# A change to a kernel

A Trainium2 kernel in Tile for eight cores. Each change is traced through the code before it is run; then its result is given, and at the end why.

## The reference

~~~python
import numpy as np
import jax
import jax.numpy as jnp
def _softmax(x, axis=-1):
    return jax.nn.softmax(x, axis=axis)
def _gelu(x):
    return jax.nn.gelu(x, approximate=True)
def _silu(x):
    return jax.nn.silu(x)
def _sigmoid(x):
    return jax.nn.sigmoid(x)
def _layernorm(x, axis=-1, eps=1e-05):
    m = jnp.mean(x, axis=axis, keepdims=True)
    v = jnp.var(x, axis=axis, keepdims=True)
    return (x - m) / jnp.sqrt(v + eps)
def _scatter_add(tgt, idx, src, axis=0):
    return tgt.at[idx].add(src)
def _segment_sum(src, seg, n):
    return jax.ops.segment_sum(src, seg, n)
kernel_name = 'mk_cond_resid_d1_seqx_r8_198ce9'
def setup_float32(seed: int=0):
    np.random.seed(seed)
    _w = jnp.asarray
    def _rec_inputs():
        import jax
        import jax.numpy as jnp
        _rk = jax.random.key(0)
        x = 7.22e-05 + 1 * jax.random.normal(jax.random.fold_in(_rk, 1), (32, 128, 128), jnp.float32)
        _lenS = 128 - jax.random.randint(jax.random.fold_in(_rk, 7), (32,), 0, max(1, 128 // 4) + 1, jnp.int32)
        _lenS2 = 128 - jax.random.randint(jax.random.fold_in(_rk, 8), (32,), 0, max(1, 128 // 4) + 1, jnp.int32)
        cond_8 = -0.104238 + 1.01173 * jax.random.normal(jax.random.fold_in(_rk, 11), (32, 8), jnp.float32)
        return (x, cond_8)
    x, cond_8 = _rec_inputs()
    def _L0_cond_setup():
        import jax, jax.numpy as jnp
        import numpy as np
        TOP_K = 2
        NUM_MOE_LAYERS = 12
        def _gemma_mlp(x, gate_w, up_w, down_w):
            g = jnp.einsum('bsh,hi->bsi', x, gate_w)
            u = jnp.einsum('bsh,hi->bsi', x, up_w)
            return jnp.einsum('bsi,ih->bsh', jax.nn.gelu(g, approximate=True) * u, down_w)
        key = jax.random.key(0)
        ks = jax.random.split(key, 8)
        B, S, H, I, E = (32, 32, 128, 512, 8)
        std = 0.02
        return {'x': jax.random.normal(ks[0], (B, S, H), jnp.float32), 'router_logits': jax.random.normal(ks[1], (B, E), jnp.float32), 'skill_gate': jax.random.normal(ks[2], (E, H, I), jnp.float32) * std, 'skill_up': jax.random.normal(ks[3], (E, H, I), jnp.float32) * std, 'skill_down': jax.random.normal(ks[4], (E, I, H), jnp.float32) * std, 'shared_gate': jax.random.normal(ks[5], (H, I), jnp.float32) * std, 'shared_up': jax.random.normal(ks[6], (H, I), jnp.float32) * std, 'shared_down': jax.random.normal(ks[7], (I, H), jnp.float32) * std}
    _L0_cond_all = _L0_cond_setup()
    _L0_cond_in = {k: v for k, v in _L0_cond_all.items() if k in ('skill_gate', 'skill_up', 'skill_down', 'shared_gate', 'shared_up', 'shared_down')}
    del _L0_cond_all
    return {'x': x, 'cond_8': cond_8, 'L0_cond_skill_gate': _L0_cond_in['skill_gate'], 'L0_cond_skill_up': _L0_cond_in['skill_up'], 'L0_cond_skill_down': _L0_cond_in['skill_down'], 'L0_cond_shared_gate': _L0_cond_in['shared_gate'], 'L0_cond_shared_up': _L0_cond_in['shared_up'], 'L0_cond_shared_down': _L0_cond_in['shared_down']}
def reference_float32(x, cond_8, L0_cond_skill_gate, L0_cond_skill_up, L0_cond_skill_down, L0_cond_shared_gate, L0_cond_shared_up, L0_cond_shared_down):
    import jax
    import jax.numpy as jnp
    def _L0_cond_ref(x, router_logits, skill_gate, skill_up, skill_down, shared_gate, shared_up, shared_down):
        import jax, jax.numpy as jnp
        import numpy as np
        TOP_K = 2
        NUM_MOE_LAYERS = 12
        def _gemma_mlp(x, gate_w, up_w, down_w):
            g = jnp.einsum('bsh,hi->bsi', x, gate_w)
            u = jnp.einsum('bsh,hi->bsi', x, up_w)
            return jnp.einsum('bsi,ih->bsh', jax.nn.gelu(g, approximate=True) * u, down_w)
        B = x.shape[0]
        E = skill_gate.shape[0]
        rw = jax.nn.softmax(router_logits.astype(jnp.float32), axis=-1)
        w, sel = jax.lax.top_k(rw, TOP_K)
        w = w / w.sum(axis=-1, keepdims=True)
        w = w.astype(x.dtype)
        scale = 1.0 / NUM_MOE_LAYERS
        w = scale * w + (1.0 - scale) * jax.lax.stop_gradient(w)
        dense_w = jnp.zeros((B, E), x.dtype).at[jnp.arange(B)[:, None], sel].add(w)
        def step(acc, params):
            g, u, d, we = params
            return (acc + we[:, None, None] * _gemma_mlp(x, g, u, d), None)
        out, _ = jax.lax.scan(step, jnp.zeros_like(x), (skill_gate, skill_up, skill_down, dense_w.T))
        out = out + _gemma_mlp(x, shared_gate, shared_up, shared_down)
        return out
    x = x + _L0_cond_ref(x, cond_8, L0_cond_skill_gate, L0_cond_skill_up, L0_cond_skill_down, L0_cond_shared_gate, L0_cond_shared_up, L0_cond_shared_down)
    return x
_drawn_inputs = setup_float32
def setup_float32(seed=0):
    import zlib
    import numpy as np
    out = dict(_drawn_inputs(seed))
    spreads = {}
    factors = {'cond_8': 7.115,
     'L0_cond_skill_gate': 6.409,
     'L0_cond_skill_up': 6.323,
     'L0_cond_skill_down': 6.326,
     'L0_cond_shared_gate': 4.734,
     'L0_cond_shared_up': 4.652,
     'L0_cond_shared_down': 4.649}
    for name, (base, spread) in spreads.items():
        noise = np.random.default_rng([zlib.crc32(name.encode()), seed]).standard_normal(out[name].shape)
        drawn = base * np.exp(spread * noise) if base else spread * noise
        out[name] = jnp.asarray(drawn.astype(out[name].dtype))
    for name, factor in factors.items():
        out[name] = (out[name] * factor).astype(out[name].dtype)
    return out
def setup_inputs():
    return {k: jnp.asarray(v).astype(jnp.bfloat16) for k, v in setup_float32(0).items()}
def reference(**inputs):
    out = reference_float32(**{k: v.astype(jnp.float32) for k, v in inputs.items()})
    return jax.tree.map(lambda v: v.astype(jnp.bfloat16), out)
~~~

## The kernel

This version passes the check below.

~~~python
from concourse import mybir, bass
from concourse.libnrt import PhysicalAddress, logical_to_physical_core_id
from concourse.kernels.custom_comms.operand import get_peer_info
from concourse.masks import make_identity
PAIR = ("core_a", "core_b")
E = mybir.EngineType
BF = mybir.dt.bfloat16
F32 = mybir.dt.float32
I32 = mybir.dt.int32
U32 = mybir.dt.uint32
ACTF = mybir.ActivationFunctionType
ALU = mybir.AluOpType
def input_shard_spec():
    return {
        "x": (PAIR, None, None),
        "cond_8": (PAIR, None),
        "L0_cond_skill_gate": (None, None, "hbm"),
        "L0_cond_skill_up": (None, None, "hbm"),
        "L0_cond_skill_down": (None, "hbm", None),
        "L0_cond_shared_gate": (None, "hbm"),
        "L0_cond_shared_up": (None, "hbm"),
        "L0_cond_shared_down": ("hbm", None),
    }
def _address(arm, rank):
    base = arm.logical - arm.logical % 8
    return PhysicalAddress.from_phys(
        logical_to_physical_core_id(base + rank, arm.node_id_4), arm.node_id_4
    )
def _route(arm, rank):
    p = get_peer_info(arm.pa, _address(arm, rank))
    return dict(pid=p.peer_pid, routing_id=p.peer_routing_id, dma_engine_mask=p.peer_dma_mask)
def _engines(src_pa, dst_pa):
    return get_peer_info(src_pa, dst_pa).peer_dma_mask.bit_count()
def kernel(tc, ins, outs):
    nc = tc.nc
    out = outs[0]
    x, cond = ins["x"], ins["cond_8"]
    with (
        tc.sbuf_pool(name="sb", bufs=1) as pool,
        tc.sbuf_pool(name="act", bufs=6) as apool,
        tc.psum_pool(name="psg", bufs=2) as gpool,
        tc.psum_pool(name="psu", bufs=3) as upool,
        tc.psum_pool(name="acc", bufs=1) as cpool,
    ):
        xn = pool.tile([128, 1024], BF, name="xn")
        ident = pool.tile([128, 128], BF, name="ident")
        cb = pool.tile([8, 8], BF, name="cb")
        sg = pool.tile([128, 256], BF, name="sg")
        su = pool.tile([128, 256], BF, name="su")
        sd = pool.tile([128, 2, 128], BF, name="sd")
        wgu = pool.tile([128, 2, 8 * 256], BF, name="wgu")
        wd = pool.tile([128, 8 * 256], BF, name="wd")
        sgu = {b: pool.tile([128, 2, 256], BF, name=f"sgu{b}") for b in range(1, 8)}
        sdn = {b: pool.tile([128, 256], BF, name=f"sdn{b}") for b in range(8)}
        xT = pool.tile([128, 2, 512], BF, name="xT")
        xw = pool.tile([128, 2, 2, 512], BF, name="xw")
        mx = pool.tile([8, 8], BF, name="mx")
        mi = pool.tile([8, 8], U32, name="mi")
        place = pool.tile([8, 12], BF, name="place")
        vals = pool.tile([8, 4], BF, name="vals")
        spread = pool.tile([8, 4, 12], BF, name="spread")
        ones = pool.tile([8, 128], BF, name="ones")
        dd = pool.tile([128, 8], F32, name="dd")
        th = pool.tile([128, 8], F32, name="th")
        wts = pool.tile([128, 16], F32, name="wts")
        offs = pool.tile([128, 16], I32, name="offs")
        junk = pool.tile([128, 512], BF, name="junk")
        jact = pool.tile([128, 1], F32, name="jact")
        part = [pool.tile([128, 128], BF, name=f"part{i}") for i in range(4)]
        recv = [pool.tile([128, 128], BF, name=f"recv{i}") for i in range(4)]
        ys = [pool.tile([128, 128], BF, name=f"y{i}") for i in range(4)]
        gat = [pool.tile([64, 8, 2, 128], BF, name=f"gat{i}") for i in range(4)]
        nc.sync.dma_start(
            out=xn[:].rearrange("p (g f) -> p g f", g=2),
            in_=x.rearrange("b s h -> (b s h)").rearrange("(g p f) -> p g f", g=2, p=128),
        )
        nc.sync.dma_start(out=cb[:], in_=cond[:, :])
        nc.sync.dma_start(out=sg[:], in_=ins["L0_cond_shared_gate"][:, :])
        nc.sync.dma_start(out=su[:], in_=ins["L0_cond_shared_up"][:, :])
        Wv = wgu[:].rearrange("p g (e f) -> p g e f", e=8)
        for e in (slice(0, 2), slice(2, 4), slice(4, 6), slice(6, 8)):
            nc.sync.dma_start(out=Wv[:, 0, e], in_=ins["L0_cond_skill_gate"][e].rearrange("e h i -> h e i"))
        nc.sync.dma_start(
            out=sd[:], in_=ins["L0_cond_shared_down"].rearrange("(p c) h -> p c h", c=2)
        )
        nc.sync.dma_start(out=Wv[:, 1], in_=ins["L0_cond_skill_up"].rearrange("e h i -> h e i"))
        nc.sync.dma_start(
            out=wd[:].rearrange("p (e f) -> p e f", e=8),
            in_=ins["L0_cond_skill_down"].rearrange("e (p c) h -> p e (c h)", c=2),
        )
        nc.vector.memset(junk[:], 0.0)
        make_identity(nc, ident[:])
        nc.scalar.activation(jact[:], junk[:, 0:1], ACTF.Gelu_apprx_tanh)
        own_p = nc.tensor.partition_id() & 1
        accP = cpool.tile([128, 512], F32, name="accP")
        accO = [cpool.tile([128, 256], F32, name=f"accO{i}") for i in range(2)]
        def own_acc(i):
            return (accP, 0) if i == 3 else (accO[i % 2], i // 2 * 128)
        with tc.collective(
            replica_groups=[list(range(8))],
            shared_outs=[t[:] for t in recv + gat],
            sems=8,
        ) as cc, tc.manual_schedule(engines={E.PE, E.DVE, E.Activation, E.Pool}):
            jp = gpool.tile([128, 512], F32, name="g")
            for _ in range(5):
                nc.tensor.matmul(jp[:, 0:512], lhsT=junk[:, 0:128], rhs=junk[:], start=True, stop=True)
            xps = [upool.tile([128, 512], F32, name="u"), accP]
            for s in range(2):
                xv = xps[s][:].rearrange("h (b o p e) -> h e o b p", b=4, o=2, e=2)
                g = 1 - own_p if s == 0 else own_p
                for j in range(4):
                    nc.tensor.matmul(
                        xv[:, j // 2, j % 2], lhsT=xn[:, bass.ds(g * 512 + j * 128, 128)], rhs=ident[:],
                        start=True, stop=True,
                    )
            nc.vector.memset(ones[:], 1.0)
            nc.vector.tensor_copy(place[:, 0:8], ident[0:8, 0:8])
            nc.vector.tensor_copy(place[:, 8:12], ident[0:8, 0:4])
            nc.vector.max(out=mx[:], in_=cb[:])
            nc.vector.max_index(out=mi[:], in_max=mx[:], in_values=cb[:])
            nc.vector.tensor_copy(vals[:, 2:4], mx[:, 0:2])
            nc.vector.tensor_scalar(vals[:, 0:2], mi[:, 0:2], 256, None, op0=ALU.mult)
            nc.vector.tensor_tensor(
                out=spread[:], in0=place[:].unsqueeze(1).to_broadcast([8, 4, 12]),
                in1=vals[:].unsqueeze(2).to_broadcast([8, 4, 12]), op=ALU.mult,
            )
            routes = accO[0]
            nc.tensor.matmul(
                routes[:, 0:32].rearrange("p (v b) -> p v b", v=4), lhsT=ones[:],
                rhs=spread[:, :, bass.ds((1 - own_p) * 4, 8)], start=True, stop=True,
            )
            for i in range(2):
                nc.scalar.copy(xT[:, 0, i * 256:(i + 1) * 256], xps[0][:, i * 256:(i + 1) * 256])
            nc.vector.tensor_copy(offs[:], routes[:, 0:16])
            nc.vector.tensor_copy(dd[:], routes[:, 16:24])
            nc.vector.tensor_tensor(out=dd[:], in0=dd[:], in1=routes[:, 24:32], op=ALU.subtract)
            nc.vector.tensor_copy(xT[:, 1, 0:256], xps[1][:, 0:256])
            def scale_x(s, ks):
                for k in ks:
                    nc.gpsimd.tensor_tensor(
                        out=xw[:, s, k, :].rearrange("h (b t) -> h b t", b=4),
                        in0=xT[:, s, :].rearrange("h (b t) -> h b t", b=4),
                        in1=wts[:, k * 8 + s * 4:k * 8 + (s + 1) * 4].unsqueeze(2).to_broadcast([128, 4, 128]),
                        op=ALU.mult,
                    )
            def offsets(engine, first, end):
                _, vals = nc.values_load_multi_w_load_instructions(
                    offs[0:1, first:end], engines=[engine], min_val=0, max_val=7 * 256,
                    skip_runtime_bounds_check_because="an index that max_index finds among 8 columns, times 256",
                )
                return list(vals)
            off_v, off_g, off_a, off_p = {}, {}, {}, {}
            by_act, by_dve, by_pool = (nc.scalar.copy, off_a), (nc.vector.tensor_copy, off_v), (nc.gpsimd.tensor_copy, off_g)
            def fetch_gu(b, by):
                copy, off = by
                copy(sgu[b][:], wgu[:, :, bass.ds(off[b], 256)])
            def fetch_part(b, by, which):
                copy, off = by
                copy(sgu[b][:, which], wgu[:, which, bass.ds(off[b], 256)])
            def fetch_down(b, by):
                copy, off = by
                copy(sdn[b][:], wd[:, bass.ds(off[b], 256)])
            def gate_up(b, k, which, c):
                if k == 0 or b == 0:
                    return wgu[:, which, c:][:, bass.ds(off_p[b, k], 128, 2)]
                return sgu[b][:, which, c:256:2]
            def down_w(b, k, c):
                if k == 0 or b == 1:
                    return wd[:, c * 128:][:, bass.ds(off_p[b, k], 128)]
                return sdn[b][:, c * 128:(c + 1) * 128]
            started = set()
            def down(bank, lo, n, lhsT, rhs, stop=False):
                nc.tensor.matmul(
                    bank[:, lo:lo + n], lhsT=lhsT, rhs=rhs, start=bank.name not in started, stop=stop,
                    skip_group_check=True,
                )
                started.add(bank.name)
            units = [("s", 0, 0, 0, 256), ("s", 0, 0, 256, 256), ("s", 0, 1, 0, 512)]
            units += [("s", 1, c, 0, 512) for c in range(2)]
            ALL = ((0, 0), (1, 0), (0, 1), (1, 1))
            units += [("r", s, b, ALL) for s, b in ((0, 0), (0, 1), (0, 2), (1, 0), (0, 3), (1, 1))]
            units += [("r", 1, 2, ((k, 0), (k, 1))) for k in range(2)]
            units += [("r", 1, 3, ((k, 0), (k, 1))) for k in range(2)]
            hs = {}
            def weigh():
                nc.scalar.activation(th[:], dd[:], ACTF.Tanh, scale=0.5)
                nc.vector.tensor_scalar(wts[:, 0:8], th[:], 0.5, 0.5, op0=ALU.mult, op1=ALU.add)
                nc.vector.tensor_scalar(wts[:, 8:16], th[:], -0.5, 0.5, op0=ALU.mult, op1=ALU.add)
            acts = {}
            def products(u, which, dst, fill):
                kind, s, i = u[:3]
                if kind == "s":
                    t0, width = u[3:]
                    nc.tensor.matmul(
                        dst[:, 0:width], lhsT=(sg, su)[which][:, i:256:2], rhs=xT[:, s, t0:t0 + width],
                        start=True, stop=True,
                    )
                    return width
                t = slice(i * 128, (i + 1) * 128)
                for q, (k, c) in enumerate(u[3]):
                    nc.tensor.matmul(
                        dst[:, q * 128:(q + 1) * 128], lhsT=gate_up(s * 4 + i, k, which, c),
                        rhs=xw[:, s, k, t] if which else xT[:, s, t], start=True, stop=True,
                    )
                    if fill:
                        for each in fill.pop(0):
                            each()
                return 128 * len(u[3])
            def gate_stage(u, fill):
                gp = gpool.tile([128, 512], F32, name="g")
                width = products(u, 0, gp, fill)
                a = apool.tile([128, 512], BF, name="a")
                nc.scalar.activation(a[:, 0:width], gp[:, 0:width], ACTF.Gelu_apprx_tanh)
                acts[u] = a
            def mult_stage(u, fill):
                up = upool.tile([128, 512], F32, name="u")
                width = products(u, 1, up, fill)
                h = apool.tile([128, 512], BF, name="h")
                nc.vector.tensor_tensor(
                    out=h[:, 0:width], in0=up[:, 0:width], in1=acts.pop(u)[:, 0:width], op=ALU.mult
                )
                hs[u] = h
            def up_stage(u, fill=(), between=()):
                fill = list(fill)
                gate_stage(u, fill)
                for each in between:
                    each()
                mult_stage(u, fill)
            def shared_down(u, tokens=range(4)):
                _, s, i, t0, width = u
                h = hs[u]
                for q in range(width // 128):
                    if t0 // 128 + q in tokens:
                        bank, lo = (accP, t0 + q * 128) if s == 0 else own_acc(q)
                        yield lambda bank=bank, lo=lo, q=q: down(bank, lo, 128, h[:, q * 128:(q + 1) * 128], sd[:, i, :])
            def down_stage(u):
                kind, s, i = u[:3]
                if kind == "s":
                    for each in shared_down(u):
                        each()
                    return
                h = hs.pop(u)
                b = s * 4 + i
                bank, lo = (accP, i * 128) if s == 0 else own_acc(i)
                order = list(enumerate(u[3]))
                if s == 0:
                    order.sort(key=lambda each: each[1])
                for q, (k, c) in order:
                    last = k == 1 and c == 1 and (s == 0 and i == 3 or s == 1 and i > 0)
                    down(bank, lo, 128, h[:, q * 128:(q + 1) * 128], down_w(b, k, c), stop=last)
                if s == 0:
                    nc.scalar.copy(part[i][:], bank[:, lo:lo + 128])
            def add_shared(i):
                started.discard(accP.name)
                for u in S[3:]:
                    for each in shared_down(u, (i,)):
                        each()
            def add_residual(i):
                bank, lo = own_acc(i)
                down(bank, lo, 128, xT[:, 1, i * 128:(i + 1) * 128], ident[:])
            def add_recv(i):
                bank, lo = own_acc(i)
                down(bank, lo, 128, ident[:], recv[i][:])
            def pull(i, copy):
                bank, lo = own_acc(i)
                copy(ys[i][:], bank[:, lo:lo + 128])
            def pull_sum(i):
                bank, lo = own_acc(i)
                nc.vector.tensor_tensor(out=ys[i][:], in0=bank[:, lo:lo + 128], in1=recv[i][:], op=ALU.add)
            def home(arm, i):
                r = arm.logical % 8
                for o in range(2):
                    cc.remote_dma(
                        gat[i][:, r, o, :], ys[i][o * 64:(o + 1) * 64, :], remote_sem=cc.sems[4 + i], **_route(arm, 0)
                    )
            def to_peer(arm, p):
                to = _route(arm, arm.logical % 8 ^ 1)
                cc.remote_dma(recv[p][:], part[p][:], remote_sem=cc.sems[p], **to)
                return to["dma_engine_mask"].bit_count()
            act, dve = nc.scalar.copy, nc.vector.tensor_copy
            S, R, O, H = units[:5], units[5:11], units[11:13], units[13:]
            up_stage(S[0], between=[weigh])
            up_stage(S[1])
            nc.scalar.copy(xT[:, 1, 256:512], xps[1][:, 256:512])
            scale_x(0, (0, 1))
            scale_x(1, (0, 1))
            off_g.update(zip(range(2, 8), offsets(E.Pool, 10, 16)))
            for j, v in enumerate(offsets(E.PE, 0, 10)):
                off_p[j % 8, j // 8] = v
            up_stage(S[2])
            off_v.update(zip(range(2, 5), offsets(E.DVE, 10, 13)))
            off_a.update(zip(range(2), offsets(E.Activation, 8, 10)))
            down_stage(S[0])
            up_stage(S[3])
            up_stage(S[4])
            fetch_gu(2, by_dve)
            fetch_gu(5, by_pool)
            fetch_down(2, by_pool)
            fetch_gu(6, by_pool)
            for each in shared_down(S[1]):
                each()
            fetch_part(1, by_act, 0)
            add_residual(0)
            up_stage(R[0], fill=[
                (lambda: add_residual(1),), (lambda: add_residual(2),), *((each,) for each in shared_down(S[2])),
            ])
            fetch_part(1, by_act, 1)
            fetch_gu(4, by_dve)
            up_stage(R[1], fill=[
                (), *((each,) for each in shared_down(S[3], range(3))), (),
                *((each,) for each in shared_down(S[4], range(3))),
            ])
            fetch_gu(3, by_dve)
            fetch_down(0, by_act)
            up_stage(R[2])
            down_stage(R[0])
            up_stage(R[3])
            down_stage(R[1])
            for arm in tc.SwitchCoreId([E.Pool], n=128):
                for p in range(2):
                    k = to_peer(arm, p)
            for p in range(4):
                cc.wait_inc(cc.sems[p], k, acquire=[recv[p][:]])
            fetch_down(4, by_pool)
            fetch_gu(7, by_pool)
            fetch_down(3, by_pool)
            for b in range(5, 8):
                fetch_down(b, by_pool)
            up_stage(R[4])
            up_stage(R[5])
            down_stage(R[2])
            add_recv(0)
            down_stage(R[3])
            pull(0, act)
            up_stage(O[0])
            up_stage(O[1])
            down_stage(R[4])
            gate_stage(H[0], [])
            down_stage(R[5])
            pull_sum(1)
            gate_stage(H[1], [])
            mult_stage(H[0], [])
            mult_stage(H[1], [])
            add_recv(2)
            down_stage(O[0])
            down_stage(O[1])
            pull(2, act)
            add_shared(3)
            add_residual(3)
            down_stage(H[0])
            add_recv(3)
            down_stage(H[1])
            pull(3, act)
            outv = out.rearrange("(r b) (p o) h -> b p r (o h)", b=4, o=2)
            for arm in tc.SwitchCoreId([E.Pool, E.SP], n=128):
                to_peer(arm, 2)
                home(arm, 0)
                to_peer(arm, 3)
                for b in range(1, 4):
                    home(arm, b)
                if arm.logical % 8 == 0:
                    total = 2 * sum(_engines(_address(arm, q), arm.pa) for q in range(8))
                    for b in range(4):
                        cc.wait_inc(cc.sems[4 + b], total, acquire=[gat[b][:]])
                        nc.sync.dma_start(out=outv[b], in_=gat[b][:].rearrange("p r o h -> p r (o h)"))
~~~

## The check

Each version is built for the chip and then run in the instruction-level simulator with its race detector on. The run must end, and the outputs must be finite and agree with the reference within bounds. A version can fail by a data race, a semaphore race, a deadlock, NaN or inf, wrong values, a read of memory that it has not written, or a refusal by the build. The simulator fills memory that was never written with NaN and refuses most reads of bytes that still belong to an earlier tile. Tile gives a tile its slot at its first write; tiles of one tag take their slots in the order in which the code first writes them, while other ready work may be reordered; a deadlock over slots is found when the kernel is built. The race detector takes semaphore waits and drains, with what follows from them, as order. Queue order serves between TensorE's matmuls and transposes, except in the row-tile case below; on another engine it does not order a compute instruction's write after an earlier compute instruction's read, whatever the distance. It also counts as data races, when nothing orders them, two engines on one PSUM bank and 32-partition quadrant, reads included; two matmuls from different row tiles of one tiling mode into one bank and quadrant; and two Pool instructions in which different Q7 cores both read or both write the same 16 partitions, the cores being counted from each operand's start partition. A wait on an engine's compute instruction covers its earlier compute instructions. Most reads of SBUF or PSUM bytes last written under another tensor's name are refused, padding included.

## Change 1, to the kernel above

~~~diff
--- before.py
+++ after.py
@@ -178,7 +178,8 @@
             units = [("s", 0, 0, 0, 256), ("s", 0, 0, 256, 256), ("s", 0, 1, 0, 512)]
             units += [("s", 1, c, 0, 512) for c in range(2)]
             ALL = ((0, 0), (1, 0), (0, 1), (1, 1))
-            units += [("r", s, b, ALL) for s, b in ((0, 0), (0, 1), (0, 2), (1, 0), (0, 3), (1, 1))]
+            units += [("r", 0, 0, ALL), ("r", 0, 1, ((0, 0), (0, 1), (1, 0), (1, 1)))]
+            units += [("r", s, b, ALL) for s, b in ((0, 2), (1, 0), (0, 3), (1, 1))]
             units += [("r", 1, 2, ((k, 0), (k, 1))) for k in range(2)]
             units += [("r", 1, 3, ((k, 0), (k, 1))) for k in range(2)]
             hs = {}
@@ -306,6 +307,10 @@
             ])
             fetch_part(1, by_act, 1)
             fetch_gu(4, by_dve)
+            late = [each for each in shared_down(S[4], range(3))]
+            up_stage(R[1], fill=[*((each,) for each in shared_down(S[3], range(3))), (), (), late])
+            fetch_part(1, by_act, 1)
+            fetch_gu(4, by_dve)
             up_stage(R[1], fill=[
                 (), *((each,) for each in shared_down(S[3], range(3))), (),
                 *((each,) for each in shared_down(S[4], range(3))),
~~~

### Trace

1. The diff in order.
 - Hunk 1: `R[1]`, the unit for s=0, b=1, gets the order `((0, 0), (0, 1), (1, 0), (1, 1))` instead of `ALL`. It touches column blocks of the `g`, `a`, `u` and `h` tiles.
 - Hunk 2 adds `late`, an `up_stage(R[1], fill=[...])`, a `fetch_part(1, by_act, 1)` and a `fetch_gu(4, by_dve)`. The earlier `up_stage(R[1], fill=[ (), *(...S[3]...), (), *(...S[4]...) ])` stays below as context. Touched: one more tile of tags `g`, `a`, `u` and `h`, `sgu1`, `sgu4`, and the banks `accO0` and `accO1`.

2. Hunk 1: does the new order break the pairing of h columns with down weights? `products` puts pair q at `dst[:, q * 128:(q + 1) * 128]`, gate and up alike. In `down_stage`, `order = list(enumerate(u[3]))` carries q with its (k, c), and for s == 0 it is sorted by (k, c). With the new tuple q runs 0,1,2,3 against (0,0),(0,1),(1,0),(1,1); before it ran 0,2,1,3. Each h block meets its own `down_w(1, k, c)`. The `stop` needs i == 3 for s == 0, so it is untouched. The reorder is consistent.

3. New fill list: `*((each,) ...S[3], range(3))` gives 3 entries, then `()`, `()`, `late`, 6 in all. `products` runs 4 matmuls for the gate and 4 for the up, popping under `if fill`. Pops 1-3 issue S[3] tokens 0, 1, 2; pop 4 is empty; the up stage's first pop is empty and its second issues the three S[4] lambdas. All six are issued, and the remaining two matmuls see an empty list.

4. Operands of those lambdas: `shared_down` reads `hs[u]` for S[3] and S[4], both written by `up_stage(S[3])` and `up_stage(S[4])` before. `own_acc(0)` is accO0 at 0, `own_acc(1)` accO1 at 0, `own_acc(2)` accO0 at 128. Both bank names are already in `started`, through `add_residual(0)` and the fill of `up_stage(R[0])`, so start is False and each matmul adds.

5. The retained context call: are its contributions the same ones? Its fill has `()`, 3 from S[3], `()`, 3 from S[4]: eight entries against eight matmuls. So all six lambdas are issued again, with the same h blocks, the same `sd[:, i, :]` and the same destinations. `down` still passes start False. The Trainium skill's PSUM page says a matmul without `first_mm` adds where the bit is set, and the bits are set by the first pass. Columns 0:128 of accO0 thus receive S[3] c=0 twice and S[4] c=1 twice; likewise accO1 0:128 and accO0 128:256.

6. Does anything clear these between the passes or later? `started.discard` is only called with `accP.name` in `add_shared`. `own_acc(3)` is accP, so token block 3 gets its shared part once. No start lands on accO0 or accO1 afterwards. `pull(0, act)`, `pull_sum(1)` and `pull(2, act)` therefore carry a doubled local half of the shared expert for three of four own batches.

7. Is the excess small? The shared weights are about 0.02 × 4.7 = 0.094. Gate and up products have a spread near 0.094 × sqrt(128) = 1.06, and the 256 local hidden columns give an excess of a few tenths to about one per element, next to outputs of a few units. No rounding-level bound covers that.

8. Could the duplicated stage hang first? Tag `h` has 6 slots; S[3] and S[4] stay live until `add_shared(3)`, leaving 4. The first R[1] h has only its DVE write, which no reader follows, so its release depends on that write alone. At R[2] the live ones are S[3], S[4], R[0], R[1] and R[2], five; at R[5], S[3], S[4], R[2] to R[5], six. Tags `g` and `u` release after the Gelu and the multiply. `acts.pop(u)` empties the entry that the second gate stage refills. No cycle appears.

9. The repeated fetches: `sgu1` half 1 and `sgu4` are rewritten with the same bytes at the same register offsets by the same engines. The rewrite of `sgu1` follows the first PE reads, and Tile tracks that write-after-read and emits its wait. Operands are SBUF copies as before. No race is shown.

10. The certain fault is double accumulation into accO0 and accO1, finite on every schedule, and nothing found precedes it. The forecast is wrong values.

Verdict before the run: it gives wrong values (chance of passing: 3 in 100).

### Result

The version gave wrong values.

~~~text
AssertionError: relative error 2.339812e-01 > 2e-2
assert 0.23398122364513407 < 0.02
~~~

## Trying a fix

Step 5 found it: the retained second up_stage(R[1]) call issues all six shared_down lambdas again, so accO0 and accO1 hold doubled shared parts for tokens 0 to 2. That excess gives the relative error 0.2339812 against 2e-2. One issue of each lambda, in the new fill, is needed.

~~~diff
--- before.py
+++ after.py
@@ -310,10 +310,4 @@
             late = [each for each in shared_down(S[4], range(3))]
             up_stage(R[1], fill=[*((each,) for each in shared_down(S[3], range(3))), (), (), late])
-            fetch_part(1, by_act, 1)
-            fetch_gu(4, by_dve)
-            up_stage(R[1], fill=[
-                (), *((each,) for each in shared_down(S[3], range(3))), (),
-                *((each,) for each in shared_down(S[4], range(3))),
-            ])
             fetch_gu(3, by_dve)
             fetch_down(0, by_act)
~~~

The new call alone issues the six lambdas once, at pops 1 to 3 and 6 of eight possible, and both banks are already started. The first fetches still fill sgu1 and sgu4 before their reads, and the R[1] block order stays paired with its down weights. Tile counts return to those of the passing kernel. The remaining risk is a fault that the doubled sums hid, and none shows in the code. Chance of passing: 96 in 100.

The patched version passed the check.

The run confirms that issuing each shared term once brings the values within bounds; the patched version was not run on a chip. The patch cures the fault and keeps both the reordered `R[1]` and the new fill list. It gives up only the repeated `R[1]` stage and fetches. By the code, an empty fill on the retained call would also end the doubling. The hunks were not tested apart.

## Why change 1 failed

The Trainium skill's PSUM page gives the deciding rule: a matmul without `first_mm` adds where the bit is set. Before the change one `up_stage(R[1], ...)` call issued each of the six terms once, and nothing else guarded the sums. By the same accumulation rule a chip would compute the doubled sum too (not run).

The trace in hindsight. The forecast was right, and for the real cause: step 5, with step 6 showing that nothing clears the sums. Step 3's count holds: the added call issues six lambdas in its first six of eight matmuls. Step 7 rested on an estimate; the reported error settles that the excess is far above the bound.

Step 8's count "at R[5], S[3], S[4], R[2] to R[5], six" holds. `up_stage(R[5])` comes before `down_stage(R[2])`, but `down_stage(R[0])` and `down_stage(R[1])` have run, so six live h tiles fill the six slots of tag `h`; the `a` tiles share `apool` under their own tag and take none of them. That the failing run reached a value comparison settles the doubt about a hang. The patched version keeps the tuple of step 2 and passes, which bears out that the reorder is consistent.

To carry over. When a change adds a call that issues accumulating matmuls with start False, count how often each term is added to each bank range. The call that it stands in for must be gone or must no longer issue those terms.
